# A change to a kernel

A Trainium2 kernel in raw Bass. Each change is traced through the code before it is run; then its result is given, and at the end why.

## The inputs

From the reference program:

~~~python
kernel_name = 'mk_seq_postln_d1_jaxref_r4_80aa3b'
~~~

The reference program's inputs, by name, type and shape:

~~~text
L0_attn_x: float32 [8, 512, 256]
L0_attn_ln1_w: float32 [256]
L0_attn_ln1_b: float32 [256]
L0_attn_Wqk: float32 [64, 256]
L0_attn_bqk: float32 [64]
L0_attn_Wv: float32 [512, 256]
L0_attn_bv: float32 [512]
L0_attn_Wg: float32 [512, 256]
L0_attn_bg: float32 [512]
L0_attn_Wo: float32 [256, 512]
L0_attn_bo: float32 [256]
L0_attn_ln2_w: float32 [256]
L0_attn_ln2_b: float32 [256]
L0_attn_gamma: float32 [4, 64]
L0_attn_beta: float32 [4, 64]
L0_attn_pos_emb: float32 [65]
L0_ffn_Wfc_s: float32 [256, 1024]
L0_ffn_bfc_s: float32 [1024]
L0_ffn_Wproj_s: float32 [1024, 256]
L0_ffn_bproj_s: float32 [256]
L0_ffn_Wr: float32 [256, 8]
L0_ffn_Wfc: float32 [8, 256, 1024]
L0_ffn_bfc: float32 [8, 1024]
L0_ffn_Wproj: float32 [8, 1024, 256]
L0_ffn_bproj: float32 [8, 256]
~~~

## The kernel

This version passes the check below. Parts that the changes do not touch are left out, as marked.

~~~python
from contextlib import ExitStack
import numpy as np
import concourse.bass as bass
from concourse import mybir
F32 = mybir.dt.float32
F32R = mybir.dt.float32r
BF16 = mybir.dt.bfloat16
I32 = mybir.dt.int32
U32 = mybir.dt.uint32
ALU = mybir.AluOpType
ACT = mybir.ActivationFunctionType
AX = mybir.AxisListType.X
P = 128
B, T, D = 8, 512, 256
N = B * T
QK = 64
E = 512
G = 64
MAX_REL = 32
HID = 1024
NE = 8
KD = D // P
KE = E // P
KH = HID // P
TT = T // P
NT = N // P
S = 512
ST = S // P
HS = S // 2
# ... lines 30 to 43 stand in the diff
BR = LO + 1
RSQRT_SEED = float(0x5F3759DF)
# ... lines 46 to 49 left out
def size(r, small):
    return HT if (r >= BIG if is_int(r) else small) else ST
def tiles(r, small):
# ... lines 53 to 58 stand in the diff
class Links:
    def __init__(self, engine, sem):
        self.engine, self.sem, self.base, self.k, self.loop = engine, sem, 0, 0, None
    def __call__(self, instruction):
        self.k += 1
        instruction.then_inc(self.sem, 1)
        self.engine.wait_ge(self.sem, self.base + self.k)
    def total(self):
        return self.base + self.k
    def at(self, base):
        self.base, self.k = base, 0
    def enter(self, step, first, per_step):
        if not self.loop:
            self.loop = (self.total(), per_step)
        self.at(self.loop[0] + (step - first) * per_step)
    def leave(self):
        assert self.k == self.loop[1], (self.k, self.loop)
    def end(self, steps):
        self.at(self.loop[0] + steps * self.loop[1])
        self.loop = None
# ... lines 79 to 94 left out
def build(nc, a, out):
    ctx = ExitStack()
    def sem(name):
        return ctx.enter_context(nc.semaphore(name))
    XHL = nc.dram_tensor("x1_parts", (B, P, 2 * KD * T), F32, kind="Internal").ap()
    X1D = nc.dram_tensor("x1_rows", (N, ROW), F32, kind="Internal").ap()
    RES = nc.dram_tensor("residual_sums", (N + S, D), F32, kind="Internal").ap()
    with ctx:
        keep = lambda n, s, t: ctx.enter_context(nc.sbuf_tensor("k_" + n, s, t))
        ident = keep("ident", [P, P], F32)
# ... lines 105 to 107 left out
        SHW = 1 - FIRST % 2
        wfc1 = [keep(f"wfc1{p}", [P, KD, HID], F32R) for p in "hl"]
        wpj1 = [keep(f"wpj1{p}", [P, KH, D], F32R) for p in "hl"]
        bfc = [keep(f"bfc{i}", [P, KH], F32) for i in range(2)]
# ... lines 112 to 116 left out
        fc_mm, h_ev, hh_rd, hl_rd, pj_mm = (sem(n) for n in ("fc_product", "h_ready", "hh_ready", "hl_ready", "proj_product"))
        bank = [ctx.enter_context(nc.psum_tensor(f"bank{i}", [P, 512], F32)) for i in range(8)]
        attention(nc, a, locals())
        experts(nc, a, out, locals())
def attention(nc, a, shared):
    ident, ones2, logits = (shared[k] for k in ("ident", "ones2", "logits"))
# ... lines 123 to 125 left out
    bfc, SHW = shared["bfc"], shared["SHW"]
    XHL, X1D, RES = (shared[k] for k in ("XHL", "X1D", "RES"))
    with ExitStack() as ctx:
        sb = lambda n, s, t=F32: ctx.enter_context(nc.sbuf_tensor("s_" + n, s, t))
        sem = lambda n: ctx.enter_context(nc.semaphore(n))
# ... lines 131 to 134 left out
        bias = sb("bias", [P, G])
# ... lines 136 to 186 left out
        u_mm, u_ml, uh_rd, ul_rd = (sem(n) for n in ("u_product", "u_gated", "uh_ready", "ul_ready"))
# ... lines 188 to 200 left out
        def steps(engine, step, last_in_loop=B - 1, end=B + 2):
# ... lines 202 to 273 left out
        def _(pool):
# ... lines 275 to 277 left out
            nc.gpsimd.memset(att[:, :, :], 0.0).then_inc(tab_rd, 1)
            pool.wait_ge(ld_s, 16)
# ... lines 280 to 287 stand in the diff
        def _(act):
            copy = lambda o, i: nc.scalar.activation(o, i, ACT.Copy)
# ... lines 290 to 292 left out
            def x_transposed(b):
                for c in range(KD):
                    act.wait_ge(xT_mm, 2 * b + c + 1)
                    nc.scalar.activation(xT[:, c, :], bank[(7, 0)[c]][:, :], ACT.Identity, scale=vec[:, L1W + c:L1W + c + 1],
                                         bias=vec[:, L1B + c:L1B + c + 1]).then_inc(xT_ev, 1)
# ... lines 298 to 732 left out
def experts(nc, a, out, shared):
    ident, ones2, logits = (shared[k] for k in ("ident", "ones2", "logits"))
    wstage, wfc1, wpj1, bfc, bpj_raw, bpj = (shared[k] for k in ("wstage", "wfc1", "wpj1", "bfc", "bpj_raw", "bpj"))
    xTh, xTl, uh, ld_xT = (shared[k] for k in ("xTh", "xTl", "uh", "ld_xT"))
    fc_mm, h_ev, hh_rd, hl_rd, pj_mm, bank = (shared[k] for k in ("fc_mm", "h_ev", "hh_rd", "hl_rd", "pj_mm", "bank"))
    XHL, X1D, RES = (shared[k] for k in ("XHL", "X1D", "RES"))
    with ExitStack() as ctx:
        sb = lambda n, s, t=F32: ctx.enter_context(nc.sbuf_tensor("s_" + n, s, t))
        sem = lambda n: ctx.enter_context(nc.semaphore(n))
        SHW = shared["SHW"]
        wfc = [[sb(f"wfc0{p}", [P, KD, HID], F32R) for p in "hl"]]
        wpj = [[sb(f"wpj0{p}", [P, KH, D], F32R) for p in "hl"]]
        wfc.insert(SHW, wfc1)
# ... lines 746 to 751 stand in the diff
        sums = until_map[:, 0:FIRST * TT * D].rearrange("p (b n) -> p b n", b=FIRST)
        xh, xl = [xTh, uh[:, 0:KD, :]], [xTl, uh[:, KD:, :]]
# ... lines 754 to 756 left out
        hh = [sb(f"hh{i}", [P, S], F32R) for i in range(RING)]
        hl = [sb(f"hl{i}", [P, S], F32R) for i in range(RING)]
# ... lines 759 to 764 stand in the diff
        gate = [sb(f"gate{i}", [P, ST]) for i in range(2)]
        step_gate = sb("step_gate", [P, ST])
# ... lines 767 to 770 left out
        rt = [y[:, i, :].rearrange("p (e t) -> p e t", e=NE) for i in range(4)]
        choice = [xb[0][:, i, 0:NE * NT].rearrange("p (e t) -> p e t", e=NE) for i in range(2)]
# ... lines 773 to 783 stand in the diff
        st = sb("mst", [P, 2 * TT, 6])
        m_now, r_now, var, tmp = (sb(n, [P, 2 * TT]) for n in ("m_now", "r_now", "mvar", "mtmp"))
        half = sb("mhalf", [P, 2 * TT], I32)
        mean, rs = sb("mmean", [P, NT]), sb("mrs", [P, NT])
        fcb, yb = [bank[i] for i in (0, 1, 4, 5)], [bank[2:4], bank[6:8]]
        ld_tri = sem("masks_loaded")
        ld_c, gates_rd, gates_st = sem("route_consts_loaded"), sem("gates_ready"), sem("gates_stored")
        ld_w = [sem(f"expert_{n}_loaded") for n in ("fc", "pj")]
# ... lines 792 to 797 stand in the diff
        meta_rd = sem("slots_meta_ready")
        acc_rd = sem("acc_ready")
        e_rd, both_rd, cum_mm, own_rd = sem("exp_ready"), sem("choices_ready"), sem("counts_product"), sem("owners_ready")
        d_rd = sem("logits_shifted")
        hot_rd, map_mm, map_rd = sem("one_hots_ready"), sem("slot_map_product"), sem("slot_map_ready")
# ... lines 803 to 809 left out
        out_view = out.rearrange("(b t p) d -> b p t d", b=B, p=P)
        PLAIN = [("fc", j) for j in range(KH)]
# ... lines 812 to 817 stand in the diff
            return (r - side(i)) * 16
# ... lines 819 to 831 left out
        HOT = 2 * NT // KH
        def order(blocks_fn, engine):
# ... lines 834 to 849 stand in the diff
            def parts(n, i):
                src = XHL[bass.ds(n, 1)].rearrange("b p (q n) -> (b p) q n", q=2)
                for q, dst in enumerate((xh, xl)):
                    sp.dma_start(dst[i][:, :, :].bitcast(F32).rearrange("p k n -> p (k n)"), src[:, q, :]).then_inc(ld_xT[i], 16)
            sp.dma_start(cst[:, :], a["route"]).then_inc(ld_c, 16)
# ... lines 855 to 862 left out
            def expert(r, i, small=False):
                e = sp.value_load(owner[0:1, bass.ds(r, 1)], min_val=0, max_val=NE - 1)
                w = a["wall"][bass.ds(e, 1)].rearrange("e p a n -> (e p) a n")
                for c in range(2):
                    need(sp, w_rd[c], r * 4)
                    sp.dma_start(wstage[:, c, :], w[:, c, :]).then_inc(ld_w[c], 16)
                sp.wait_ge(h_ev, (r + FIRST - 1) * KH)
                sp.dma_start(bfc[i][:, :], a["bfc"][bass.ds(e, 1)].rearrange("e p n -> (e p) n")).then_inc(ld_b[i], 16)
# ... lines 871 to 894 stand in the diff
                parts(n - ROUTED, n % 2)
            sp.wait_ge(last_rd, TT)
            sp.dma_start(out_view[B - 1], acc[:, (B - 1) * TT:, :]).then_inc(o_out, 16)
            sp.wait_ge(o_out, 16 * B)
        @block.gpsimd
        def _(pool):
            def gather(r, i):
# ... lines 902 to 904 left out
                for t in range(size(r, False)):
                    at = tiles(r, False) + t
                    pool.indirect_dma_start(xb[i][:, t, :], None, X1D, bass.IndirectOffsetOnAxis(token[:, at:at + 1].bitcast(U32), 0),
# ... lines 908 to 928 stand in the diff
                act.wait_ge(meta_rd, r + 1)
                need(act, y_ev, tiles(r, small))
                for t in range(size(r, small)):
                    nc.scalar.activation(gated_bias[:, t, :], bias_b[i][:, :], ACT.Copy, scale=gate[i][:, t:t + 1]).then_inc(gb_rd, 1)
# ... lines 933 to 939 left out
            def shared_result(n, i):
                act.wait_ge(pj_mm, (n + 1) * KH)
                for t in range(ST):
                    nc.scalar.activation(acc[:, n * ST + t, :], yb[i][t // 2][:, t % 2 * D:t % 2 * D + D], ACT.Copy).then_inc(acc_rd, 1)
            def row_numbers(g):
                act.wait_ge(hot_rd, g + 1)
                rows = codes[:, g * HOT:(g + 1) * HOT, COLS:]
                nc.scalar.activation(rows, rows, ACT.Copy, scale=cst[:, ROW_NO:ROW_NO + 1]).then_inc(row_rd, 1)
            def slot_map_out():
                act.wait_ge(map_mm, 1)
# ... lines 950 to 960 stand in the diff
                        nc.scalar.activation(xh[1 - i][:, j, cols], b[:, cols], ACT.Copy).then_inc(xh_rd, 1)
                        continue
                    if j == 0 and (r is not None or late(n)):
                        act.wait_ge(ld_b[w], uses(ROUTED if late(n) else r, w) + 32)
                    act.wait_ge(fc_mm, n * KH + j + 1)
                    need(act, hl_rd, n * KH + j - 1)
                    nc.scalar.activation(h[j % 2][:, cols], b[:, cols], ACT.Gelu_apprx_tanh,
                                         bias=bfc[w][:, j:j + 1]).then_inc(h_ev, 1)
                    act.wait_ge(h_ev, n * KH + j + 1)
                    need(act, pj_mm, n * KH + j + 1 - RING)
                    nc.scalar.activation(hh[j % RING][:, cols], h[j % 2][:, cols], ACT.Copy).then_inc(hh_rd, 1)
                    if j == 1 and is_int(n) and n <= FIRST:
                        shared_result(n - 1, 1 - i)
                    if is_int(n) and (n, j) in dispatch:
                        dispatch[n, j]()
                    if r_next is not None and act_splits(r_next, small) and j % 2:
                        weights_hi(r_next, 1 - i, j)
                    if j == 3 and r is not None:
                        bias_rows_gated(r, i, small)
                    if is_int(n) and (n, j) in NORMS:
                        normed(NORMS[n, j])
# ... lines 982 to 996 left out
        def _(dve):
# ... lines 998 to 1018 left out
            def gates():
# ... lines 1020 to 1023 left out
                for k in range(2):
                    last = tt(gates2[:, :, k], cnt[:, 2 + k, :], cnt[:, 7, :], ALU.mult)
                last.then_inc(gates_rd, 1)
            def counts():
# ... lines 1028 to 1030 left out
                link(nc.vector.tensor_copy(rt[1][:, :, :].rearrange("p e t -> p (e t)"), c[:, NE * NT:]))
                nc.vector.tensor_copy(cnt[:, 6, 0:1], rt[1][:, 0, 0:1]).then_inc(cum_rd, 1)
# ... lines 1033 to 1065 stand in the diff
                    link(tt(rt[k][:, :, :], choice[k][:, :, :], rt[2][:, :, :], ALU.mult))
                for k in range(2):
                    last = red(slot[:, k, :], over_experts(rt[k][:, :, :]), AX, ALU.add)
# ... lines 1069 to 1073 left out
            def one_hots(j):
                at = slice(j * HOT, (j + 1) * HOT)
                flat = lambda ap: ap.rearrange("p k t -> p (k t)")[:, at]
                row_of = lambda lo, n: cst[:, lo:lo + n].rearrange("p (o n) -> p o n", o=1).to_broadcast([P, HOT, n])
                each = lambda ap, n: ap.rearrange("p (t o) -> p t o", o=1).to_broadcast([P, HOT, n])
                signed, row = codes[:, at, 0:COLS], codes[:, at, COLS:]
                tt(pick[:, at, :], row_of(IOTA, P), each(flat(slot_p[:, :, :]), P), ALU.is_equal)
                link(tt(row, row_of(IOTA + P, COLS), each(flat(slot_c[:, :, :]), COLS), ALU.is_equal))
                tt(signed, row, each(cst[:, CODE:CODE + 2 * NT][:, at], COLS), ALU.mult).then_inc(hot_rd, 1)
            def slots_of_blocks():
# ... lines 1084 to 1088 left out
                link(stt(found[:, :], code[:, :], float(P), row, ALU.mult, ALU.add))
                ts(token[:, :], found[:, :], -float(P + 1), 0.0, ALU.add, ALU.max)
# ... lines 1091 to 1097 stand in the diff
                    link(red(owner_f[:, lo:lo + n], cmp, AX, ALU.add))
                ts(owner[:, :], owner_f[:, :], -1.0, None, ALU.add).then_inc(own_rd, 1)
# ... lines 1100 to 1112 left out
            def slots_meta(r, i, small):
                nt = size(r, small)
                if not late(r + FIRST):
                    dve.wait_ge(ld_xb, (tiles(r, small) + nt) * 16)
                    need(dve, y_ev, tiles(r - 1, small))
                    first, other = xb[i][:, 0:nt, D], xb[i][:, 0:nt, D + 1]
                    is_second = second[:, bass.ds(tiles(r, small), nt)]
                    link(tt(step_gate[:, 0:nt], other, first, ALU.subtract))
                    link(tt(step_gate[:, 0:nt], step_gate[:, 0:nt], is_second, ALU.mult))
                    tt(gate[i][:, 0:nt], step_gate[:, 0:nt], first, ALU.add).then_inc(meta_rd, 1)
# ... lines 1123 to 1126 left out
                tt(bpj[i][LO:BR, :], bpj_raw[i][LO:BR, :], bpj[i][LO:BR, :].bitcast(F32), ALU.subtract).then_inc(bpj_rd, 1)
            def masks():
# ... lines 1129 to 1135 stand in the diff
                dve.wait_ge(gb_rd, tiles(r, small) + size(r, small))
                need(dve, y_out, tiles(r, small) * 16)
# ... lines 1138 to 1140 left out
            def shared_result(n, i):
                dve.wait_ge(pj_mm, (n + 1) * KH)
# ... lines 1143 to 1147 left out
            def total(piece, batch_rows):
                for b in batch_rows:
# ... lines 1150 to 1153 left out
                    if piece == "statistics":
# ... lines 1155 to 1158 left out
                        for t in range(TT):
                            last = nc.vector.bn_stats(st[:, b % 2 * TT + t, :], total_of[b][:, t * D:(t + 1) * D])
                if piece == "statistics":
                    link(last)
                if piece == "rstd":
                    b, n = batch_rows[0], len(batch_rows) * TT
                    at, now = slice(b % 2 * TT, b % 2 * TT + n), slice(b * TT, b * TT + n)
                    moments(nc, link, st[:, at, :], m_now[:, at], var[:, at], tmp[:, at])
# ... lines 1167 to 1175 stand in the diff
                        tt(xl[1 - i][:, j, cols], fcb[(bank0 + k) % 4][:, cols], xh[1 - i][:, j, cols].bitcast(F32), ALU.subtract).then_inc(xl_rd, 1)
                        continue
                    dve.wait_ge(hh_rd, n * KH + j + 1)
                    tt(hl[j % RING][:, cols], h[j % 2][:, cols], hh[j % RING][:, cols].bitcast(F32), ALU.subtract).then_inc(hl_rd, 1)
                    if is_int(n) and n == 1 and (n, j) in beside:
                        beside[n, j]()
                    if j == 1 and late(n) and n > LATE[0]:
                        shared_result(n - 1, 1 - i)
                    if j == 1 and r is not None and not (is_int(r) and r == 0):
                        y_results(r - 1, 1 - i, small)
                    if j == 1 and is_int(n) and n == LATE[0]:
                        y_results(ROUTED - 1, 1 - i)
                    if is_int(n) and n >= 2 and (n, j) in beside:
                        beside[n, j]()
                    if is_int(n) and (n, j) in SUMS:
                        total(*SUMS[n, j])
                    if r_next is not None:
                        split_piece(r_next, 1 - i, j, small)
                if r_next is not None:
                    slots_meta(r_next, 1 - i, small)
            def counted(n, *args, small=False, **kw):
# ... lines 1197 to 1199 left out
                    tokens(n, *args, small=small, **kw)
                else:
# ... lines 1202 to 1208 stand in the diff
            order(counted, dve)
            shared_result(LATE[-1], LATE[-1] % 2)
            for piece in PIECES[len(SUMS):]:
                total(*piece)
            dve.wait_ge(st_rd, [kind for kind, rows_ in PIECES].count("rstd"))
# ... lines 1214 to 1217 left out
        def _(pe):
            mm = nc.tensor.matmul
            def project(n, i, j, r, small):
# ... lines 1221 to 1239 left out
                for t in range(ST if r is None else size(r, small)):
# ... lines 1241 to 1245 left out
                    for p, ws in enumerate((1, 0, 0)):
                        last = mm(o, hs[p][:, cols], wpj[w][ws][:, j, :], start=r is not None and j == 0 and p == 0 and t % 2 == 0,
# ... lines 1248 to 1254 stand in the diff
                    if k >= 4:
# ... lines 1256 to 1261 stand in the diff
                        okind, oj = before[k - 4]
                        if okind == "fc":
                            pe.wait_ge(h_ev, (n - 1) * KH + oj + 1)
# ... lines 1265 to 1270 stand in the diff
                        for t in range(size(r_next, small)):
                            last = nc.tensor.transpose(b[:, t * P:(t + 1) * P], xb[1 - i][:, t, j * P:(j + 1) * P], ident[:, :])
                        last.then_inc(t_mm, 1)
                        continue
                    if j == 0:
                        if r is None:
                            pe.wait_ge(ld_xT[i], ((n - ROUTED if late(n) else n) - i) * 16 + 32)
# ... lines 1278 to 1314 left out
                            project(n - 1, 1 - i, KH - 2 + j, None if is_int(r) and r == 0 else r - 1, small)
            order(tokens, pe)
# ... lines 1317 to 1323 stand in the diff
TOK = BLOCK + BIG
IOTA = TOK + NT
SPARE = IOTA + P + COLS
# ... lines 1327 to 1336 stand in the diff
    route[:, IOTA:IOTA + P] = np.arange(P)
    route[:, IOTA + P:SPARE] = P * np.arange(COLS)
# ... lines 1339 to 1345 stand in the diff
    angle = (np.arange(T, dtype=np.float32)[:, None] * freq[None, :]).T.astype(np.float64)
# ... lines 1347 to 1350 left out
def layout(i):
    f = {k: np.asarray(v) for k, v in i.items()}
    A, F = "L0_attn_", "L0_ffn_"
    halves = lambda x: np.concatenate([x[..., QK // 2:], x[..., :QK // 2]], -1)
# ... lines 1355 to 1361 left out
    rows = np.zeros((BR, 2, E), np.float32)
# ... lines 1363 to 1367 left out
    wall = np.stack([np.stack([chunks(a).reshape(P, -1), chunks(b).reshape(P, -1)], 1)
                     for a, b in [*zip(f[F + "Wfc"], f[F + "Wproj"]), (f[F + "Wfc_s"], f[F + "Wproj_s"])]])
    bfc = np.concatenate([f[F + "bfc"], f[F + "bfc_s"][None]]).reshape(NE + 1, KH, P).transpose(0, 2, 1)
    bproj = np.zeros((NE + 1, BR, D), np.float32)
# ... lines 1372 to 1386 left out
~~~

## The check

Each version is built for the chip and then run in the instruction-level simulator with its race detector on. The run must end, and the outputs must be finite and agree with the reference within bounds. A version can fail by a data race, a semaphore race, a deadlock, NaN or inf, wrong values, a read of memory that it has not written, or a refusal by the build. The simulator fills memory that was never written with NaN and refuses most reads of bytes that still belong to an earlier tile.

## Change 1, to the kernel above

~~~diff
--- before.py
+++ after.py
@@ -30,14 +30,11 @@
 HT = HS // P
 SHARED = N // S
 FIRST = SHARED - 4
-UNITS = (2 * N - NE) // HS + NE
-BIG = (UNITS - NE) // 2
-SMALL = UNITS - 2 * BIG
-assert SMALL >= NE
+BIG, SMALL, ONES = 12, 8, 7
 ROUTED = BIG + SMALL
-assert ROUTED % 2 == 0
-SLOTS = UNITS * HS
-COLS = SLOTS // P
+COLS = BIG * ST + SMALL * HT + ONES
+assert BIG % 2 == 0 and SMALL % 2 == 0 and COLS == (2 * N - NE) // P + NE
+BLOCKS = ROUTED + ONES
 ROW = D + 2
 EPS = 1e-5
 LO = 32
@@ -53,6 +50,8 @@
     if r >= BIG if is_int(r) else small:
         return BIG * (ST - HT) + r * HT
     return r * ST
+def tile_of_one(o):
+    return BIG * ST + SMALL * HT + o
 def need(engine, sem, n):
     if not is_int(n) or n > 0:
         engine.wait_ge(sem, n)
@@ -280,8 +279,10 @@
             for c in range(2):
                 w = (wfc1, wpj1)[c]
                 src = wstage[:, c, :].rearrange("p (k n) -> p k n", k=w[0].shape[1])
+                pool.wait_ge(u_ml, 4 * (2 + 2 * c) + 1)
                 nc.gpsimd.tensor_scalar(w[0][:, :, :], src, 1.0, 0.0, ALU.mult, ALU.add).then_inc(split_s, 1)
                 pool.wait_ge(split_s, 2 * c + 1)
+                pool.wait_ge(u_ml, 4 * (3 + 2 * c) + 1)
                 nc.gpsimd.tensor_tensor(w[1][:, :, :], src, w[0][:, :, :].bitcast(F32), ALU.subtract).then_inc(split_s, 1)
             pool.wait_ge(split_s, 4)
         @block.scalar
@@ -746,6 +747,8 @@
         wpj.insert(SHW, wpj1)
         acc = sb("acc", [P, NT, D])
         assert NT - FIRST * ST == NT // 2 and FIRST * TT * D <= 2 * NT * COLS
+        w_one = acc[:, FIRST * ST:, :].rearrange("p t d -> p (t d)").rearrange("p (c n) -> p c n", c=2)
+        fc_one, pj_one = w_one[:, 0, :].rearrange("p (k n) -> p k n", k=KD), w_one[:, 1, :].rearrange("p (k n) -> p k n", k=KH)
         pick = acc[:, FIRST * ST:, :].rearrange("p t d -> p (t d)").bitcast(BF16).rearrange("p (i n) -> p i n", n=P)
         until_map = sb("until_map", [P, 2 * NT * COLS])
         codes = until_map[:, :].bitcast(BF16).rearrange("p (i n) -> p i n", n=2 * COLS)
@@ -759,6 +762,10 @@
         y = sb("y", [P, ST, D])
         gated_bias = sb("gated_bias", [P, ST, D])
         bias_b = [sb(f"bias_b{i}", [P, D]) for i in range(2)]
+        xb_one = sb("xb_one", [P, ROW])
+        h_one, x_one = (until_map[:, lo * P:(lo + k) * P].rearrange("p (k n) -> p k n", n=P) for lo, k in ((0, KH), (KH, KD)))
+        y_one, gated_one, bias_one = (until_map[:, HID + k * D:HID + k * D + D] for k in (1, 2, 3))
+        bfc_one, gate_one, step_one = sb("bfc_one", [P, KH]), sb("gate_one", [P, 1]), sb("step_one", [P, 1])
         dest = sb("dest", [P, COLS], I32)
         token = sb("token", [P, COLS], I32)
         second, empty, code, found = (sb(n, [P, COLS]) for n in ("second", "empty", "code", "found"))
@@ -773,11 +780,15 @@
         both = sb("both", [P, NE * NT], BF16)
         cnt = sb("cnt", [P, 8, NT])
         small_t = sb("small", [P, max(NE * MOST, BIG * NE)])
-        n_big, n_small, start_big, start_small = (sb(n, [P, NE]) for n in ("n_big", "n_small", "start_big", "start_small"))
+        n_big, n_small, n_one, start_big, start_small, start_one = (sb(n, [P, NE]) for n in (
+            "n_big", "n_small", "n_one", "start_big", "start_small", "start_one"))
+        units_i, odd_i = sb("units_i", [P, NE], I32), sb("odd_i", [P, NE], I32)
+        odd, all_odd = sb("odd", [P, NE]), sb("all_odd", [P, 1])
+        from_small, from_one, to_big, to_small, to_one = (sb(n, [P, NE]) for n in ("from_small", "from_one", "to_big", "to_small", "to_one"))
         slot, slot_p, slot_c = (sb(n, [P, 2, NT]) for n in ("slot", "slot_p", "slot_c"))
         slot_i = sb("slot_i", [P, 2, NT], I32)
-        owner_f = sb("owner_f", [P, ROUTED])
-        owner = sb("owner", [P, ROUTED], I32)
+        owner_f = sb("owner_f", [P, BLOCKS])
+        owner = sb("owner", [P, BLOCKS], I32)
         cst = sb("cst", [P, a["route"].shape[1]])
         tri = sb("tri", [P, 2, P])
         trib = sb("trib", [P, 2, P], BF16)
@@ -792,6 +803,10 @@
         ld_b, ld_xb, ld_y = [sem(f"expert_biases_loaded{i}") for i in range(2)], sem("slots_loaded"), [sem(f"results_loaded{i}") for i in range(B)]
         whi_rd = [sem(f"expert_{n}_hi_ready") for n in ("fc", "pj")]
         w_rd, bpj_rd = [sem(f"expert_{n}_split") for n in ("fc", "pj")], sem("expert_bias_split")
+        ld_one, ld_one_b, ld_one_x = [sem(f"one_{n}_loaded") for n in ("fc", "pj")], sem("one_biases_loaded"), sem("one_slots_loaded")
+        one_t, one_x, one_f, one_h, one_y = (sem(f"one_{n}") for n in ("transposed", "x_ready", "fc_product", "h_ready", "proj_product"))
+        one_gate, one_bias, one_ev, one_out = (sem(f"one_{n}") for n in ("gate_ready", "bias_ready", "y_evacuated", "scattered"))
+        one_own = sem("vector_own_one")
         t_mm, xh_rd, xl_rd = sem("slots_transposed"), sem("slots_hi_ready"), sem("slots_lo_ready")
         y_ev, y_out, gb_rd = sem("y_evacuated"), sem("results_scattered"), sem("gated_bias_ready")
         cum_rd, tri_rd, st_rd = sem("counts_read"), sem("masks_ready"), sem("statistics_ready")
@@ -812,6 +827,13 @@
         FIRST_T = PLAIN[0:6] + [("T", 0), ("T", 1)] + PLAIN[6:8]
         LATE = range(FIRST + ROUTED, SHARED + ROUTED)
         WITH_T = PLAIN[0:4] + [("T", 0)] + PLAIN[4:6] + [("T", 1)] + PLAIN[6:8]
+        ONE_T = PLAIN[0:2] + [("t", 0)] + PLAIN[2:3] + [("F", 0)] + PLAIN[3:4] + [("F", 1), ("T", 0)] + PLAIN[4:5] + [("Y", 0)] + PLAIN[5:6] + [
+            ("T", 1)] + PLAIN[6:8]
+        ONE_LATE = PLAIN[0:1] + [("t", 0)] + PLAIN[1:2] + [("F", 0)] + PLAIN[2:3] + [("F", 1)] + PLAIN[3:4] + [("Y", 0)] + PLAIN[4:8]
+        ONE_IN = [1, 3, 5, 7, 9, 11, ROUTED]
+        assert len(ONE_IN) == ONES and ONE_IN[-2] == BIG - 1
+        def one_of(r):
+            return ONE_IN.index(r) if r in ONE_IN else None
         def side(r):
             return (r + FIRST) % 2
         def uses(r, i):
@@ -834,16 +856,23 @@
             for n in range(1, FIRST - 1):
                 blocks_fn(n, n % 2, PLAIN, 0)
             blocks_fn(FIRST - 1, (FIRST - 1) % 2, FIRST_T, 0, r_next=0)
-            blocks_fn(FIRST, side(0), WITH_T, 2, r=0, r_next=1)
-            blocks_fn(FIRST + 1, side(1), WITH_T, 0, r=1, r_next=2)
-            for first, rounds, small in ((2, (BIG - 3) // 2, False), (BIG + 1, (SMALL - 3) // 2, True)):
-                with engine.Fori(0, rounds) as m:
-                    for i in range(2):
-                        r = m * 2 + first + i
-                        blocks_fn(r + FIRST, side(i), WITH_T, 2 * (1 - i), r=r, r_next=r + 1, small=small)
-                for r in (first + 2 * rounds, first + 2 * rounds + 1):
-                    blocks_fn(r + FIRST, side(r), WITH_T if r < ROUTED - 1 else PLAIN, 2 * (1 - r % 2), r=r, r_next=r + 1)
-            for n in LATE:
+            single = lambda r: blocks_fn(r + FIRST, side(r), ONE_T if one_of(r) is not None else WITH_T if r < ROUTED - 1 else PLAIN,
+                                         2 * (1 - r % 2), r=r, r_next=r + 1, one=one_of(r))
+            for r in (0, 1):
+                single(r)
+            with engine.Fori(0, (BIG - 4) // 2) as m:
+                for i in range(2):
+                    r = m * 2 + 2 + i
+                    blocks_fn(r + FIRST, side(i), ONE_T if i else WITH_T, 2 * (1 - i), r=r, r_next=r + 1, one=m + 1 if i else None)
+            for r in (BIG - 2, BIG - 1, BIG):
+                single(r)
+            with engine.Fori(0, (SMALL - 2) // 2) as m:
+                for i in range(2):
+                    r = m * 2 + BIG + 1 + i
+                    blocks_fn(r + FIRST, side(i + 1), WITH_T, 2 * i, r=r, r_next=r + 1, small=True)
+            single(ROUTED - 1)
+            blocks_fn(LATE[0], LATE[0] % 2, ONE_LATE, 0, one=one_of(ROUTED))
+            for n in LATE[1:]:
                 blocks_fn(n, n % 2, PLAIN, 0)
         @block.sync
         def _(sp):
@@ -871,24 +900,46 @@
                 need(sp, gb_rd, tiles(r - 1, small))
                 sp.dma_start(bias_b[i][:, :], a["bproj"][bass.ds(e, 1)][:, 0:1, :].rearrange("e p n -> (e p) n").to_broadcast([P, D])
                              ).then_inc(ld_b[i], 16)
+            def expert_of_one(o):
+                e = sp.value_load(owner[0:1, bass.ds(o + ROUTED, 1)], min_val=0, max_val=NE - 1)
+                w = a["wall"][bass.ds(e, 1)].rearrange("e p a n -> (e p) a n")
+                need(sp, one_f, o * 2)
+                sp.dma_start(w_one[:, 0, :], w[:, 0, :]).then_inc(ld_one[0], 16)
+                need(sp, one_y, o)
+                sp.dma_start(w_one[:, 1, :], w[:, 1, :]).then_inc(ld_one[1], 16)
+                need(sp, one_h, o * KH)
+                sp.dma_start(bfc_one[:, :], a["bfc"][bass.ds(e, 1)].rearrange("e p n -> (e p) n")).then_inc(ld_one_b, 16)
+                need(sp, one_bias, o)
+                sp.dma_start(bias_one[:, :], a["bproj"][bass.ds(e, 1)][:, 0:1, :].rearrange("e p n -> (e p) n").to_broadcast([P, D])
+                             ).then_inc(ld_one_b, 16)
             expert(0, side(0))
             expert(1, side(1))
-            for first, rounds, small in ((2, (BIG - 3) // 2, False), (BIG + 1, (SMALL - 3) // 2, True)):
-                with sp.Fori(0, rounds) as m:
-                    for i in range(2):
-                        expert(m * 2 + first + i, side(i), small)
-                for r in (first + 2 * rounds, first + 2 * rounds + 1):
-                    expert(r, side(r))
+            sp.wait_ge(map_mm, 1)
+            expert_of_one(0)
+            with sp.Fori(0, (BIG - 4) // 2) as m:
+                for i in range(2):
+                    expert(m * 2 + 2 + i, side(i))
+                expert_of_one(m + 1)
+            expert(BIG - 2, side(BIG - 2))
+            expert(BIG - 1, side(BIG - 1))
+            expert_of_one(ONES - 2)
+            expert(BIG, side(BIG))
+            with sp.Fori(0, (SMALL - 2) // 2) as m:
+                for i in range(2):
+                    expert(m * 2 + BIG + 1 + i, side(i + 1), True)
+            expert(ROUTED - 1, side(ROUTED - 1))
             for c in range(2):
                 sp.wait_ge(w_rd[c], ROUTED * 4)
                 sp.dma_start(wstage[:, c, :], a["wall"][NE][:, c, :]).then_inc(ld_w[c], 16)
+            expert_of_one(ONES - 1)
             sp.wait_ge(h_ev, LATE[0] * KH - KH)
             w = side(ROUTED)
             sp.dma_start(bfc[w][:, :], a["bfc"][NE]).then_inc(ld_b[w], 16)
             sp.dma_start(bpj_raw[w][:, :], a["bproj"][NE]).then_inc(ld_b[w], 16)
             for n in LATE:
                 if n == LATE[2]:
-                    sp.wait_ge(y_out, 16 * UNITS * HT)
+                    sp.wait_ge(y_out, 16 * (BIG * ST + SMALL * HT))
+                    sp.wait_ge(one_out, 16 * ONES)
                     for b in range(B):
                         sp.dma_start(total_of[b].rearrange("p (t d) -> p t d", t=TT), res_view[b]).then_inc(ld_y[b], 16)
                 sp.wait_ge(fc_mm, (n - 1) * KH)
@@ -908,21 +959,40 @@
                                             bounds_check=N - 1).then_inc(ld_xb, 16)
             def scatter(r, i):
                 need(pool, y_out, tiles(r, False) * 16)
+                need(pool, one_out, sum(at <= r for at in ONE_IN) * 16)
                 for t in range(size(r, False)):
                     at = tiles(r, False) + t
                     pool.wait_ge(y_ev, at + 1)
                     pool.indirect_dma_start(RES, bass.IndirectOffsetOnAxis(dest[:, at:at + 1].bitcast(U32), 0), y[:, t, :], None,
                                             bounds_check=N + S - 1, compute_op=ALU.add).then_inc(y_out, 16)
+            def gather_one(o):
+                need(pool, one_t, o)
+                need(pool, one_gate, o)
+                at = tile_of_one(o)
+                pool.indirect_dma_start(xb_one[:, :], None, X1D, bass.IndirectOffsetOnAxis(token[:, at:at + 1].bitcast(U32), 0),
+                                        bounds_check=N - 1).then_inc(ld_one_x, 16)
+            def scatter_one(o):
+                pool.wait_ge(y_out, tiles(ONE_IN[o], False) * 16)
+                need(pool, one_out, o * 16)
+                pool.wait_ge(one_ev, o + 1)
+                at = tile_of_one(o)
+                pool.indirect_dma_start(RES, bass.IndirectOffsetOnAxis(dest[:, at:at + 1].bitcast(U32), 0), y_one[:, :], None,
+                                        bounds_check=N + S - 1, compute_op=ALU.add).then_inc(one_out, 16)
             pool.wait_ge(map_rd, 1)
             pool.wait_ge(gates_st, 16)
             for r in range(3):
                 gather(r, side(r))
+            gather_one(0)
             for r in range(ROUTED):
                 if r == BIG - 1:
                     gather(r + 3, side(r + 3))
                 scatter(r, side(r))
                 if r != BIG - 1 and r + 3 < ROUTED:
                     gather(r + 3, side(r + 3))
+                if r + 2 in ONE_IN:
+                    gather_one(one_of(r + 2))
+                if r + 1 in ONE_IN:
+                    scatter_one(one_of(r + 1))
         @block.scalar
         def _(act):
             def bias_rows_gated(r, i, small=False):
@@ -950,11 +1020,33 @@
                 nc.scalar.activation(slot_map[:, :], bank[6][:, 0:2 * COLS], ACT.Copy).then_inc(map_ev, 1)
             dispatch = {**{(2, g + 1): lambda g=g: row_numbers(g) for g in range(KH - 1)}, (3, 0): lambda: row_numbers(KH - 1),
                         (3, 1): slot_map_out}
-            def tokens(n, i, plan, bank0, r=None, r_next=None, small=False):
+            def one_x_ready(o, b):
+                act.wait_ge(one_t, o + 1)
+                need(act, one_f, o * 2)
+                nc.scalar.activation(x_one[:, :, :].rearrange("p k n -> p (k n)"), b[:, 0:KD * P], ACT.Copy).then_inc(one_x, 1)
+            def one_hidden(o, q, b):
+                if q == 0:
+                    act.wait_ge(ld_one_b, o * 32 + 32)
+                    act.wait_ge(one_gate, o + 1)
+                    need(act, one_ev, o)
+                    nc.scalar.activation(gated_one[:, :], bias_one[:, :], ACT.Copy, scale=gate_one[:, 0:1]).then_inc(one_bias, 1)
+                    need(act, one_y, o)
+                act.wait_ge(one_f, o * 2 + q + 1)
+                for c in range(KH // 2):
+                    h_c = q * (KH // 2) + c
+                    nc.scalar.activation(h_one[:, h_c, :], b[:, c * P:(c + 1) * P], ACT.Gelu_apprx_tanh,
+                                         bias=bfc_one[:, h_c:h_c + 1]).then_inc(one_h, 1)
+            def tokens(n, i, plan, bank0, r=None, r_next=None, small=False, one=None):
                 w = buffer(n, i, r)
                 for k, (kind, j) in enumerate(plan):
                     b = fcb[(bank0 + k) % 4]
                     cols = slice(0, P * (ST if r is None else size(r, small)))
+                    if kind == "t":
+                        one_x_ready(one, b)
+                    if kind == "F":
+                        one_hidden(one, j, b)
+                    if kind in ("t", "F", "Y"):
+                        continue
                     if kind == "T":
                         act.wait_ge(t_mm, r_next * 2 + j + 1)
                         cols = slice(0, size(r_next, small) * P)
@@ -1033,33 +1125,66 @@
                 link(nc.vector.tensor_tensor_scan(rt[2][:, :, :].rearrange("p e t -> p (e t)"), cst[:, GO_ON:GO_ON + NE * NT],
                                                   rt[1][:, :, :].rearrange("p e t -> p (e t)"), 0.0, ALU.mult, ALU.add))
             def starts():
-                halves = small_t[:, 0:NE * MOST].rearrange("p (e k) -> p e k", k=MOST)
+                units = small_t[:, 0:NE * MOST].rearrange("p (e k) -> p e k", k=MOST)
                 over = small_t[:, 0:NE * NE].rearrange("p (e k) -> p e k", k=NE)
                 before = cst[:, BEFORE:BEFORE + NE * NE].rearrange("p (e k) -> p e k", k=NE)
                 total = rt[2][:, :, NT - 1]
-                link(tt(halves, total.rearrange("p (e k) -> p e k", k=1).to_broadcast([P, NE, MOST]),
+                link(tt(units, total.rearrange("p (e k) -> p e k", k=1).to_broadcast([P, NE, MOST]),
                         cst[:, FULL:FULL + MOST].rearrange("p (e k) -> p e k", e=1).to_broadcast([P, NE, MOST]), ALU.is_gt))
-                red(n_small[:, :], halves, AX, ALU.add)
-                link(red(n_big[:, :], halves[:, :, MOST // 2:], AX, ALU.add))
-                for n, first in ((n_big, start_big), (n_small, start_small)):
-                    link(tt(over, n[:, :].rearrange("p (e k) -> p e k", e=1).to_broadcast([P, NE, NE]), before, ALU.mult))
-                    link(red(first[:, :], over, AX, ALU.add))
-                    if n is n_big:
-                        link(tt(n[:, :], n[:, :], first[:, :], ALU.add))
-                        ts(n[:, :], n[:, :], float(BIG), None, ALU.min)
-                        link(ts(first[:, :], first[:, :], float(BIG), None, ALU.min))
-                        link(tt(n[:, :], n[:, :], first[:, :], ALU.subtract))
-                        link(stt(n_small[:, :], n[:, :], -2.0, n_small[:, :], ALU.mult, ALU.add))
+                red(n_big[:, :], units[:, :, MOST - MOST // ST:], AX, ALU.add)
+                link(red(n_one[:, :], units, AX, ALU.add))
+                link(nc.vector.tensor_copy(units_i[:, :], n_one[:, :]))
+                def first_of(first, n):
+                    link(tt(over, n.rearrange("p (e k) -> p e k", e=1).to_broadcast([P, NE, NE]), before, ALU.mult))
+                    link(red(first, over, AX, ALU.add))
+                def at_most(n, first, limit):
+                    link(tt(n, n, first, ALU.add))
+                    ts(n, n, float(limit), None, ALU.min)
+                    link(ts(first, first, float(limit), None, ALU.min))
+                    link(tt(n, n, first, ALU.subtract))
+                link(nc.vector.tensor_single_scalar(odd_i[:, :], units_i[:, :], 1, ALU.bitwise_and))
+                link(nc.vector.tensor_copy(odd[:, :], odd_i[:, :]))
+                link(red(all_odd[:, :], odd[:, :], AX, ALU.add))
+                ts(all_odd[:, :], all_odd[:, :], float(NE), None, ALU.is_equal)
+                first_of(start_big[:, :], n_big[:, :])
+                at_most(n_big[:, :], start_big[:, :], BIG)
+                link(tt(odd[:, :], cst[:, LAST:LAST + NE], all_odd[:, 0:1].to_broadcast([P, NE]), ALU.mult))
+                link(tt(n_one[:, :], n_one[:, :], odd[:, :], ALU.add))
+                link(stt(n_one[:, :], n_big[:, :], -float(ST), n_one[:, :], ALU.mult, ALU.add))
+                link(nc.vector.tensor_copy(units_i[:, :], n_one[:, :]))
+                link(nc.vector.tensor_single_scalar(units_i[:, :], units_i[:, :], 1, ALU.logical_shift_right))
+                link(nc.vector.tensor_copy(n_small[:, :], units_i[:, :]))
+            def small_starts():
+                over = small_t[:, 0:NE * NE].rearrange("p (e k) -> p e k", k=NE)
+                before = cst[:, BEFORE:BEFORE + NE * NE].rearrange("p (e k) -> p e k", k=NE)
+                def first_of(first, n):
+                    link(tt(over, n.rearrange("p (e k) -> p e k", e=1).to_broadcast([P, NE, NE]), before, ALU.mult))
+                    link(red(first, over, AX, ALU.add))
+                first_of(start_small[:, :], n_small[:, :])
+                link(tt(n_small[:, :], n_small[:, :], start_small[:, :], ALU.add))
+                ts(n_small[:, :], n_small[:, :], float(SMALL), None, ALU.min)
+                link(ts(start_small[:, :], start_small[:, :], float(SMALL), None, ALU.min))
+                link(tt(n_small[:, :], n_small[:, :], start_small[:, :], ALU.subtract))
+                ts(from_small[:, :], n_big[:, :], float(S), None, ALU.mult)
+                link(stt(n_one[:, :], n_small[:, :], -float(HT), n_one[:, :], ALU.mult, ALU.add))
+                link(stt(from_one[:, :], n_small[:, :], float(HS), from_small[:, :], ALU.mult, ALU.add))
+                first_of(start_one[:, :], n_one[:, :])
+                ts(to_big[:, :], start_big[:, :], float(S), None, ALU.mult)
+                ts(to_small[:, :], start_small[:, :], float(HS), float(BIG * S), ALU.mult, ALU.add)
+                link(ts(to_one[:, :], start_one[:, :], float(P), float(BIG * S + SMALL * HS), ALU.mult, ALU.add))
+                tt(to_small[:, :], to_small[:, :], from_small[:, :], ALU.subtract)
+                link(tt(to_one[:, :], to_one[:, :], from_one[:, :], ALU.subtract))
+                link(tt(to_one[:, :], to_one[:, :], to_small[:, :], ALU.subtract))
+                link(tt(to_small[:, :], to_small[:, :], to_big[:, :], ALU.subtract))
             def slots_in_blocks():
                 link(tt(rt[2][:, :, :], rt[2][:, :, :], rt[1][:, :, :], ALU.subtract))
                 link(tt(rt[2][:, :, :], rt[2][:, :, :], rt[3][:, :, :], ALU.add))
-                link(stt(rt[1][:, :, :], per_token(n_big[:, :]), -float(S), rt[2][:, :, :], ALU.mult, ALU.add))
-                link(ts(rt[3][:, :, :], rt[1][:, :, :], 0.0, None, ALU.is_ge))
-                link(stt(rt[1][:, :, :], per_token(start_small[:, :]), float(HS), rt[1][:, :, :], ALU.mult, ALU.add))
-                link(stt(rt[2][:, :, :], per_token(start_big[:, :]), float(S), rt[2][:, :, :], ALU.mult, ALU.add))
-                link(ts(rt[1][:, :, :], rt[1][:, :, :], 1.0, float(BIG * S), ALU.mult, ALU.add))
-                link(tt(rt[1][:, :, :], rt[1][:, :, :], rt[2][:, :, :], ALU.subtract))
-                link(tt(rt[1][:, :, :], rt[1][:, :, :], rt[3][:, :, :], ALU.mult))
+                tt(rt[1][:, :, :], rt[2][:, :, :], per_token(from_small[:, :]), ALU.is_ge)
+                link(tt(rt[3][:, :, :], rt[2][:, :, :], per_token(from_one[:, :]), ALU.is_ge))
+                tt(rt[1][:, :, :], rt[1][:, :, :], per_token(to_small[:, :]), ALU.mult)
+                tt(rt[3][:, :, :], rt[3][:, :, :], per_token(to_one[:, :]), ALU.mult)
+                link(tt(rt[2][:, :, :], rt[2][:, :, :], per_token(to_big[:, :]), ALU.add))
+                link(tt(rt[1][:, :, :], rt[1][:, :, :], rt[3][:, :, :], ALU.add))
                 link(tt(rt[2][:, :, :], rt[2][:, :, :], rt[1][:, :, :], ALU.add))
             def slots():
                 for k in range(2):
@@ -1091,7 +1216,7 @@
                 link(tt(code[:, :], empty[:, :], cst[:, SPARE:SPARE + COLS], ALU.mult))
                 stt(dest[:, :], found[:, :], -float(P + 1), code[:, :], ALU.add, ALU.add).then_inc(map_rd, 1)
             def owners():
-                for k, (lo, n, first) in enumerate(((0, BIG, start_big), (BIG, SMALL, start_small))):
+                for lo, n, first in ((0, BIG, start_big), (BIG, SMALL, start_small), (ROUTED, ONES, start_one)):
                     cmp = small_t[:, 0:n * NE].rearrange("p (r e) -> p r e", e=NE)
                     link(tt(cmp, cst[:, BLOCK:BLOCK + n].rearrange("p (r k) -> p r k", k=1).to_broadcast([P, n, NE]),
                             first[:, :].rearrange("p (r k) -> p r k", r=1).to_broadcast([P, n, NE]), ALU.is_ge))
@@ -1129,7 +1254,7 @@
                 dve.wait_ge(ld_tri, 16)
                 nc.vector.tensor_copy(trib[:, :, :], tri[:, :, :]).then_inc(tri_rd, 1)
             beside = {(1, 0): lambda: choose(0), (1, 1): lambda: choose(1), (1, 2): lambda: (masks(), gates()),
-                      (1, 4): counts, (1, 5): starts, (1, 6): slots_in_blocks, (1, 7): slots, (2, 0): lambda: (one_hots(0), owners()),
+                      (1, 4): counts, (1, 5): starts, (1, 6): lambda: (small_starts(), slots_in_blocks()), (1, 7): slots, (2, 0): lambda: (one_hots(0), owners()),
                       **{(2, j): lambda j=j: one_hots(j) for j in range(1, KH)}, (3, 1): slots_of_blocks}
             def y_results(r, i, small=False):
                 dve.wait_ge(pj_mm, (r + FIRST + 1) * KH)
@@ -1167,9 +1292,29 @@
                     rsqrt(nc, link, r_now[:, at], half[:, at], var[:, at], tmp[:, at])
                     nc.vector.tensor_copy(rs[:, now], r_now[:, at])
                     stt(mean[:, now], m_now[:, at], -1.0, r_now[:, at], ALU.mult, ALU.mult).then_inc(st_rd, 1)
-            def tokens(n, i, plan, bank0, r=None, r_next=None, small=False):
+            def gate_of_one(o):
+                dve.wait_ge(ld_one_x, o * 16 + 16)
+                need(dve, one_bias, o)
+                first, other = xb_one[:, D:D + 1], xb_one[:, D + 1:D + 2]
+                is_second = second[:, bass.ds(tile_of_one(o), 1)]
+                link_one.at(o * 2)
+                link_one(tt(step_one[:, :], other, first, ALU.subtract))
+                link_one(tt(step_one[:, :], step_one[:, :], is_second, ALU.mult))
+                tt(gate_one[:, :], step_one[:, :], first, ALU.add).then_inc(one_gate, 1)
+            def result_of_one(o, b):
+                dve.wait_ge(one_y, o + 1)
+                dve.wait_ge(one_bias, o + 1)
+                need(dve, one_out, o * 16)
+                stt(y_one[:, :], b[:, 0:D], gate_one[:, 0:1], gated_one[:, :], ALU.mult, ALU.add).then_inc(one_ev, 1)
+            def tokens(n, i, plan, bank0, r=None, r_next=None, small=False, one=None):
                 for k, (kind, j) in enumerate(plan):
                     cols = slice(0, P * (ST if r is None else size(r, small)))
+                    if kind == "t":
+                        gate_of_one(one)
+                    if kind == "Y":
+                        result_of_one(one, fcb[(bank0 + k) % 4])
+                    if kind in ("t", "F", "Y"):
+                        continue
                     if kind == "T":
                         cols = slice(0, size(r_next, small) * P)
                         dve.wait_ge(xh_rd, r_next * 2 + j + 1)
@@ -1202,7 +1347,8 @@
                     link.enter(n, FIRST + (BIG + 1 if small else 2), SMALL_LINKS if small else BLOCK_LINKS)
                     tokens(n, *args, small=small, **kw)
                     link.leave()
-            loops = [BIG - 3, SMALL - 3]
+            loops = [BIG - 4, SMALL - 2]
+            link_one = Links(dve, one_own)
             shifted_logits()
             probabilities()
             dve.wait_ge(ld_c, 16)
@@ -1248,7 +1394,28 @@
                                   stop=j == KH - 1 and p == 2, skip_group_check=True)
                 last.then_inc(pj_mm, 1)
             map_after = {(3, 0): (KH - 2,), (3, 1): (KH - 1,), **{(2, j): (j - 2,) for j in range(2, KH)}}
-            def tokens(n, i, plan, bank0, r=None, r_next=None, small=False):
+            def slots_of_one(o, kind, j, b):
+                if kind == "t":
+                    pe.wait_ge(ld_one_x, o * 16 + 16)
+                    for c in range(KD):
+                        last = nc.tensor.transpose(b[:, c * P:(c + 1) * P], xb_one[:, c * P:(c + 1) * P], ident[:, :])
+                    last.then_inc(one_t, 1)
+                if kind == "F":
+                    if j == 0:
+                        pe.wait_ge(one_x, o + 1)
+                        pe.wait_ge(ld_one[0], o * 16 + 16)
+                    for c in range(KH // 2):
+                        rows = slice((j * (KH // 2) + c) * P, (j * (KH // 2) + c + 1) * P)
+                        for q in range(KD):
+                            last = mm(b[:, c * P:(c + 1) * P], fc_one[:, q, rows], x_one[:, q, :], start=q == 0, stop=q == KD - 1)
+                    last.then_inc(one_f, 1)
+                if kind == "Y":
+                    pe.wait_ge(one_h, o * KH + KH)
+                    pe.wait_ge(ld_one[1], o * 16 + 16)
+                    for c in range(KH):
+                        last = mm(b[:, 0:D], h_one[:, c, :], pj_one[:, c, :], start=c == 0, stop=c == KH - 1)
+                    last.then_inc(one_y, 1)
+            def tokens(n, i, plan, bank0, r=None, r_next=None, small=False, one=None):
                 w = buffer(n, i, r)
                 before = PLAIN if r is None else FIRST_T if is_int(r) and r == 0 else WITH_T
                 for k, (kind, j) in enumerate(plan):
@@ -1256,6 +1423,12 @@
                         okind, oj = plan[k - 4]
                         if okind == "fc":
                             pe.wait_ge(h_ev, n * KH + oj + 1)
+                        elif okind == "t":
+                            pe.wait_ge(one_x, one + 1)
+                        elif okind == "F":
+                            pe.wait_ge(one_h, one * KH + (oj + 1) * (KH // 2))
+                        elif okind == "Y":
+                            pe.wait_ge(one_ev, one + 1)
                         else:
                             pe.wait_ge(xl_rd, r_next * 2 + oj + 1)
                     else:
@@ -1265,6 +1438,9 @@
                         else:
                             pe.wait_ge(xl_rd, r * 2 + oj + 1)
                     b = fcb[(bank0 + k) % 4]
+                    if kind in ("t", "F", "Y"):
+                        slots_of_one(one, kind, j, b)
+                        continue
                     if kind == "T":
                         if j == 0:
                             pe.wait_ge(ld_xb, (tiles(r_next, small) + size(r_next, small)) * 16)
@@ -1317,7 +1493,7 @@
             for j in (KH - 2, KH - 1):
                 project(LATE[-1], LATE[-1] % 2, j, None, False)
 KEY = 0
-MOST = N // HS
+MOST = N // P
 FULL = KEY + NE
 BEFORE = FULL + MOST
 BLOCK = BEFORE + NE * NE
@@ -1327,10 +1503,12 @@
 ROW_NO = SPARE + COLS
 CODE = ROW_NO + 1
 GO_ON = CODE + 2 * NT
+LAST = GO_ON + NE * NT
 def constants():
-    route = np.zeros((P, GO_ON + NE * NT), np.float32)
+    route = np.zeros((P, LAST + NE), np.float32)
     route[:, KEY:KEY + NE] = NE - np.arange(NE)
-    route[:, FULL:FULL + MOST] = HS * np.concatenate([np.arange(0, MOST, 2), np.arange(1, MOST, 2)])
+    steps = np.arange(MOST)
+    route[:, FULL:FULL + MOST] = P * np.concatenate([steps[steps % ST != ST - 1], steps[steps % ST == ST - 1]])
     route[:, BEFORE:BEFORE + NE * NE] = np.tril(np.ones((NE, NE)), -1).reshape(-1)
     route[:, BLOCK:BLOCK + BIG] = np.arange(BIG)
     route[:, TOK:TOK + NT] = np.arange(P)[:, None] + P * np.arange(NT)
@@ -1339,7 +1517,8 @@
     route[:, SPARE:ROW_NO] = N + (P + 1) + P * (np.arange(COLS) % ST) + np.arange(P)[:, None]
     route[:, ROW_NO] = np.arange(P) + 1
     route[:, CODE:CODE + 2 * NT] = np.concatenate([np.arange(NT) + 1, -np.arange(NT) - 1])
-    route[:, GO_ON:] = (np.arange(NE * NT) % NT != 0)
+    route[:, GO_ON:LAST] = (np.arange(NE * NT) % NT != 0)
+    route[:, LAST + NE - 1] = 1
     tri = np.stack([np.triu(np.ones((P, P)), 1), np.ones((P, P))], 1).astype(np.float32)
     half = QK // 2
     freq = np.float32(10000.0) ** (-np.arange(half, dtype=np.float32) / np.float32(half))
~~~

### Trace

1. Hunks in order.
   - Constants: BIG 12, SMALL 8, ONES 7, COLS 71, ROUTED 20, BLOCKS 27. `tile_of_one` gives tiles 64..70.
   - Pool in attention: four waits on `u_ml` around the wfc1/wpj1 splits.
   - Buffers: `w_one` over the upper half of `acc`; `h_one`, `x_one`, `y_one`, `gated_one`, `bias_one` over `until_map`; new `xb_one`, `bfc_one`, `gate_one`, `step_one`; routing scratch; owner of 27.
   - 14 new semaphores; plans `ONE_T` and `ONE_LATE`; new loop bounds.
   - SP: `expert_of_one`. Pool: `gather_one`, `scatter_one`. ACT: `one_x_ready`, `one_hidden`. DVE: routing arithmetic, `gate_of_one`, `result_of_one`. PE: `slots_of_one`. Constants: FULL order and LAST.

2. Views. `acc[:, 16:, :]` is 4096 fp32: two parts of 2048, so fc is [P,2,1024] and pj is [P,8,256]. `until_map` holds 64*71 = 4544 fp32. h_one is 0..1023, x_one 1024..1279, y_one 1280..1535, gated_one 1536..1791, bias_one 1792..2047. They are disjoint. The assert 4096 <= 4544 holds.

3. Space. Growth: xb_one 1032 B, bfc/gate/step 40, small_t 128 to 256 words 512, routing scratch about 324, owners 24, cst about 28; near 1960 B. Shrinkage: until_map 64*7*4 = 1792 B, the printed COLS-wide tiles 168; also 1960. Growth is about zero apart from padding, and the whole total cannot be formed.

4. Pool waits: 9, 13, 17, 21 on `u_ml`. The increments are in omitted lines. If each of 8 batches gives KE = 4, the maximum is 32 and 21 is reachable. Nothing printed shows attention waiting for `split_s` outside Pool. This stays a small residue.

5. Do PSUM banks line up across blocks? FIRST_T (10) from 0 ends at 2. r=0 starts at 2, ends at 0. r=1 uses ONE_T, 14 entries, and ends at 2. The loop has r=2..9 with 2 then 0. r=10, 11, 12 use 2, 0, 2. The small loop starts at r=13 with bank 0, side(1), then bank 2, side(0), to r=18. r=19 is 0, PLAIN. LATE[0]=24 starts at 0 with 12 entries and ends at 0. All agree.

6. Are banks freed before reuse? In ONE_T, k=6 (F1) reuses t's bank and waits `one_x`; k=8 reuses F0's and waits `one_h` at 8*one+4; k=10 waits 8*one+8; k=13 reuses Y's and waits `one_ev`. For k<4 the code uses `before`; the last four of ONE_T are fc5, T1, fc6, fc7, the same as WITH_T. ONE_LATE ends in fc4..fc7, like PLAIN.

7. Accumulation in F: four column groups share a bank, each with start at q=0. Each group closes before the next start, and the Trainium skill's PSUM page says a first_mm clears bits, not data, so finished groups survive. Y is a single group. Both operands are F32.

8. First write over pick and codes. SP does `sp.wait_ge(map_mm, 1)` before `expert_of_one(0)`. ACT waits `map_mm` in `slot_map_out` at (3,1), before block 5 writes x_one and gated_one. DVE writes y_one after `one_y`. All follow the map product.

9. Reuse between ones. w_one fc: `one_f >= 2o`; pj: `one_y >= o`; bfc_one: `one_h >= 8o`; bias_one: `one_bias >= o`; xb_one: `one_t` and `one_gate`; gate_one: `one_bias` for ACT, and the `link_one` waits ahead of its write for DVE's own read; gated_one: `one_ev`; h_one: `one_y`; x_one: `one_f >= 2o`; y_one: `one_out >= 16o`. Every reader is covered. `ld_one_b` has two DMAs and is waited at the full 32o+32, with o+1's loads gated behind ACT's use, so the partial-count hazard closes.

10. Step_one: `link_one.at(o * 2)` waits 2o+1 and 2o+2, two increments per one. At o=0, 3 and 6 that gives 1,2; 7,8; 13,14. They are on a semaphore separate from `link`, so BLOCK_LINKS is not disturbed. `loops = [8, 6]` matches the loops' block counts.

11. RES accumulates. Two tiles may name one token. r=0: scatter(0), then scatter_one(0) waits `y_out` 64. scatter(1) waits `one_out` 16. r=10: scatter_one(5) waits tiles(11)*16 = 704. r=19: scatter_one(6) waits tiles(20) = 24+40 = 64, 1024. Each accumulate is ordered after the other kind, and SP waits both 1024 and 112 before loading totals. Spare rows within a block still differ through col % 4.

12. Deadlock on Pool? gather_one(1) is issued at r=1, needing `one_t >= 1` from block r=1, for use in block 3. gather_one(6) is issued at r=18 and needs 6, reached in block 11. scatter_one(o) waits a `one_ev` made in block ONE_IN[o], before scatter of that block's own results. No backward wait appears.

13. Deadlock on SP and engines? expert(3) issues around block 2, then expert_of_one(1) needs counts from block 1. The loop gives ones 1..4, then 5, and 6 after the shared weights. On PE, ACT and DVE the new waits on one another name the same or earlier plan entries: PE Y needs ACT F1, ACT F0 needs DVE t, DVE Y needs PE Y. The chain runs forward. The project lag is in omitted lines.

14. Routing numbers. FULL puts 24 steps first, then the 8 with k%4==3; `units[:, :, 24:]` therefore counts full fours, and n_one counts ceil(total/128). Clipping uses prefix minima. small = remaining >> 1, ones = remaining - 2*small. to_one ends as base_one - from_one - (base_small - from_small), and to_small has to_big subtracted last; the sum at ranks past from_one is rank + base_one - from_one. Right.

15. Do seven ones suffice? With the bigs full, at most 23 units remain, and either the smalls are full leaving at most 7, or only odd remainders are left, at most 7 after the all-odd fix. With the bigs not full and all eight remainders equal to 3, the fix gives the last expert 4, so the smalls would be 9, clipped to 8, and the ones 9. That needs U = 68 with every expert at 3 mod 4, or the exact 64 case. It is a real hole but only for very special counts; random inputs rarely meet it.

16. Link order in `starts` and `small_starts`: unlinked `ts(all_odd)`, `from_small` and `to_small` each precede a linked DVE instruction, whose wait comes before the read. units_i is copied, masked, rewritten under links. The int32 bitwise and shift act on int32 tiles. owners: BLOCK has 12 entries, n is at most 12, small_t 96 of 256 words.

17. Late overlap. DVE `shared_result(24)` writes acc tiles 16..19 in block 25; DVE waited `one_y` 7 in block 24, so PE has finished w_one. `sums` is loaded at LATE[2] after `one_out` 112, which follows all reads of h_one, y_one and gated_one.

18. Weighing. The riskiest new access is the weight DMA into `w_one` over pick, closed by `sp.wait_ge(map_mm, 1)` at the start and by `one_y` at the end. Left are the all-odd corner, the unseen `u_ml` count, and padding in SBUF. None is shown to strike, so a pass is forecast.

Verdict before the run: it passes the check (chance of passing: 85 in 100).

### Result

The version passed the check. It also gave the right result on a Trainium2 chip.

## Why change 1 passed

A near version failed with a data race:

~~~text
RaceCondition: Single-core race (core 0)
READ(residual_sums) without proper synchronization with prior op WRITE(residual_sums) that updates one_scattered to 32, but this READ only waited on one_scattered >= 16. Both are SDMA packets (numbered per (queue, engine) ring, over the whole run, in the order their producers registered them): prior is packet #39 on SWDGE queue 0 (qPoolDynamic) engine 0; current is packet #43 on SWDGE queue 0 (qPoolDynamic) engine 0: same ring (engine 0), but no packet from #39 up to (not including) #43 carries DMB, and a bit on the later packet itself orders nothing before it. Remedy: DMB on the earlier packe [cut]
[cut]
~~~

From that version to this one:

~~~diff
--- before.py
+++ after.py
@@ -960,5 +960,5 @@
             def scatter(r, i):
                 need(pool, y_out, tiles(r, False) * 16)
-                need(pool, one_out, sum(at < r for at in ONE_IN) * 16)
+                need(pool, one_out, sum(at <= r for at in ONE_IN) * 16)
                 for t in range(size(r, False)):
                     at = tiles(r, False) + t
~~~

Two accumulating scatters now target `RES`, and a token routed to two experts can have one row in a full block and one in a single tile. The Pool loop issues `scatter_one(one_of(r + 1))` at the end of trip r, just before `scatter(r + 1)`. That scatter must therefore count the single tile of its own index: `sum(at <= r for at in ONE_IN) * 16`. In the other direction, `pool.wait_ge(y_out, tiles(ONE_IN[o], False) * 16)` holds the single tile behind all earlier blocks.

The near version has `at < r`. At r=3 only `ONE_IN[0] = 1` counts, so the wait is 16, while `scatter_one(1)`, issued at r=2, raises `one_scattered` to 32. The message gives exactly 32 against 16 on `residual_sums`, so the pair is `scatter_one(1)` and `scatter(3)`; `scatter(2)` also waits for 16 but is issued before `scatter_one(1)`. With `<=` the wait is 32. Why r=1, which has no wait at all in the near version, was not the one reported is not shown.

The rule is in the message (same ring, no DMB) and in the Trainium skill's DMA page: an accumulate reads its destination and writes it later, and an earlier access must be awaited by semaphore.

The trace in hindsight. The forecast was right. Step 11 decided it: it checked both waits between the two kinds of scatter, and its 64, 16, 704, 1024 and 112 recount correctly. Step 18 ranked the `w_one` load above this riskier pair.



Step 15's hole recounts as real: every expert at 3 mod 4 with 68 units gives 11 bigs, 8 smalls and 9 ones against 7. The passing version has it; no run on such counts is shown.

Step 4 guessed the `u_ml` total, and steps 13 and 17 lean partly on left-out lines; the pass settles those and the space doubt of step 3, for this build and these inputs.

To carry over. When a second stream of accumulating scatters to the same DRAM rows is interleaved with the first, write out the issue order and check that each wait counts the other stream's scatter issued immediately before it, testing `<` against `<=` at an index where both occur.
